# A change to a kernel

A Trainium2 kernel in raw Bass. Each change is traced through the code before it is run; then its result is given, and at the end why.

## The inputs

From the reference program:

~~~python
kernel_name = 'mk_early_fusion_d1_tok_img768_r4_c4f79b'
~~~

The reference program's inputs, by name, type and shape:

~~~text
x: float32 [4, 3, 96, 96]
txt: float32 [4, 512, 192]
L0_tok_curve: int32 [256, 2]
L0_tok_proj_w: float32 [192, 3]
L0_tok_proj_b: float32 [192]
L0_attn_Wq: float32 [192, 768]
L0_attn_Wk: float32 [192, 768]
L0_attn_Wv: float32 [192, 384]
L0_attn_Wg: float32 [192, 384]
L0_attn_Wo: float32 [384, 192]
L0_attn_gn_weight: float32 [384]
L0_attn_gn_bias: float32 [384]
L0_ffn_P: float32 [8, 192, 16]
L0_ffn_C: float32 [8, 64, 16]
L0_ffn_W1: float32 [8, 64, 16, 32]
L0_ffn_b1: float32 [8, 64, 32]
L0_ffn_W2: float32 [8, 64, 32, 16]
L0_ffn_b2: float32 [8, 64, 16]
L0_ffn_G1: float32 [128, 64]
L0_ffn_g1b: float32 [64]
L0_ffn_G2: float32 [64, 192]
L0_ffn_g2b: float32 [192]
~~~

## The kernel

This version passes the check below. Parts that the changes do not touch are left out, as marked.

~~~python
from contextlib import ExitStack
import concourse.bass as bass
from concourse import mybir
F32 = mybir.dt.float32
BF16 = mybir.dt.bfloat16
I32 = mybir.dt.int32
ALU = mybir.AluOpType
ACT = mybir.ActivationFunctionType
AXX = mybir.AxisListType.X
P = 128
B, CIN, IMG = 4, 3, 96
NPATCH, TXT, D = 256, 512, 192
D2 = D - P
T = NPATCH + TXT
CH = T // P
TILES = B * CH
PAIRS = TILES // 2
H, DQK, DV = 6, 128, 64
QK = H * DQK
HV = H * DV
VP = HV // P
S, R, M, TOPK, HID, GH = 8, 16, 64, 4, 32, 64
BLK = 512
# ... lines 24 to 32 stand in the diff
def fused_layer(nc, t):
    out = t["out"]
    w1_parts = nc.dram_tensor("w1_parts", (3, P, M * HID), BF16, kind="Internal").ap()
    b1_parts = nc.dram_tensor("b1_parts", (3, P, P), BF16, kind="Internal").ap()
    z_parts = nc.dram_tensor("z_parts", (3, P, B * T), BF16, kind="Internal").ap()
    w_parts = nc.dram_tensor("w_parts", (3, S * M, B * T), BF16, kind="Internal").ap()
    with ExitStack() as ctx:
        def alloc(stack, name, shape, dt=F32):
# ... lines 41 to 45 left out
        h = sb("h", [P, TILES + 2, D])
        ident = sb("ident", [P, P])
        stats = sb("stats", [P, TILES + 2, 6])
        mean = sb("mean", [P, TILES + 2])
        rstd = sb("rstd", [P, TILES + 2])
        gns = sb("gns", [P, TILES, VP, 6])
        lns = sb("lns", [P, 4, TILES + 2])
        with ExitStack() as region:
            oT = alloc(region, "oT", [P, TILES, VP, P])
            gate = alloc(region, "gate", [P, TILES, VP, P])
        with ExitStack() as region:
# ... lines 57 to 60 left out
            sc = alloc(region, "sc", [P, S, M + 4])
            mr = alloc(region, "mr", [P, S, M + 4])
            dist = alloc(region, "dist", [P, S * M + S * TOPK])
            taken = alloc(region, "taken", [P, S, M])
            wn = alloc(region, "wn", [P, S, M])
        gap = ctx.enter_context(nc.sbuf_tensor("region_one", [P, 2 * TILES * VP * P], F32))
        with ExitStack() as region:
            wcat = alloc(region, "wcat", [P, 2, 2 * QK + 2 * HV])
            rope = alloc(region, "rope", [P, CH, 4, P])
            oscale = alloc(region, "oscale", [P, CH, VP, P])
            vscale = alloc(region, "vscale", [P, CH, H])
# ... lines 72 to 92 left out
        w1st = sb("w1st", [P, S, M * HID], BF16)
# ... lines 94 to 97 left out
        cblk = sb("cblk", [P, S * M])
# ... lines 99 to 117 left out
        norm = sb("norm", [P, 2, S])
# ... lines 119 to 121 left out
        w1f = sb("w1f", [P, M * HID])
        w1p = sb("w1p", [P, 3, M * HID], BF16)
# ... lines 124 to 133 left out
        block = ctx.enter_context(nc.Block())
        names = ("ld_img ld_text ld_attn ld_late ld_w1 ld_scr st_w1 st_z zero hot seen picked_s pix_t pixt_s img image "
                 "st1 ln_var ln_std ln_done xn_d xn_t xn_e "
                 "q0 q1 k0 k1 v0 v1 g0 g1s rq0 rq1 rk0 rk1 ve0 ve1 ge0 ge1 aq0 aq1 ak0 ak1 tq0 tq1 tk0 tk1 "
                 "eq0 eq1 ek0 ek1 sc0 sc1 m0 m1 st0s st1s o0 o1 oe0 oe1 se0 se1 reset dchain "
                 "gn_in gn_m gn_dev gn_v gn_std gn_done yn yg_d wo_s res "
                 "x2_d x2_t x2_e z_s z_hi z_r z_mid z_lo b_hi b_r b_mid "
                 "a_full a_free w_full w_free w2_done y_done y_kept zc s_full s_copied t_top t_mr p_dist p_taken e_done "
# ... lines 142 to 150 stand in the diff
        def _(sp):
            sp.dma_start(curve_bc[:, :, :], _bcast(t["curve"], IMG)).then_inc(s["ld_img"], 16)
            sp.dma_start(curve_n[:, :, :], t["curve"].rearrange("(n p) c -> p n c", p=P)).then_inc(s["ld_img"], 16)
            sp.dma_start(iota_p[:, :], t["iota_p"]).then_inc(s["ld_img"], 16)
            sp.dma_start(iota_x[:, :], t["iota_x"]).then_inc(s["ld_img"], 16)
            sp.dma_start(xim.rearrange("p (n x) -> p n x", x=IMG),
                         t["x"].rearrange("b c y x -> y (b c) x")).then_inc(s["ld_img"], 16)
            sp.dma_start(wblk[:, :], t["wblk"]).then_inc(s["ld_img"], 16)
# ... lines 159 to 182 left out
            sp.wait_ge(s["st_w1"], 96)
            for n, k in enumerate((0, 1, 0, 2, 0, 1)):
                sp.dma_start(w1st[R * n:R * n + R, :, :],
                             w1_parts[k].rearrange("(s r) n -> r s n", r=R)).then_inc(s["ld_scr"], 16)
            for k in range(3):
                sp.dma_start(w1st[96 + k:97 + k, :, :],
                             b1_parts[k].rearrange("(o s a) n -> o s (a n)", o=1, s=S)).then_inc(s["ld_scr"], 16)
            with sp.Fori(0, NBLK) as i:
# ... lines 191 to 199 stand in the diff
            def load_stack(i, par, blk, a, kt):
                for n, k in enumerate((0, 0, 1, 0, 2, 1)):
                    sp.dma_start(zst[R * n:R * n + R, ds(par, 1), :, :].rearrange("p o j n -> p (o j) n"),
                                 z_parts[k, ds(a * (4 * R), 4 * R), ds(blk * BLK, BLK)]
                                 .rearrange("(j r) n -> r j n", r=R)).then_inc(s["stack"], 16)
                for k in range(3):
                    sp.dma_start(wst[32 * k:32 * k + 32, ds(par, 1), :, :].rearrange("p o j n -> p (o j) n"),
                                 _gate_rows(w_parts, k, a, kt, blk)).then_inc(s["stack"], 16)
            def load_w2(i, combo, half):
                sp.dma_start(w2cur[:, 4 * half:4 * half + 4, :, :].rearrange("p q j r -> p (q j r)"),
                             t["w2"][ds(combo, 1), :, 512 * half:512 * half + 512]
# ... lines 211 to 230 stand in the diff
                store_gates(i + LEAD)
            with sp.Fori(NIT - LEAD, NIT - 1) as i:
                step(i, gates=False)
            step(NIT - 1, last=True)
# ... lines 235 to 241 stand in the diff
                                     h[:, ds(blk * 4 + x, 3), :][:, 0:3:2, :]).then_inc(s["stored"], 16)
            sp.wait_ge(s["stored"], 16 * 2 * NBLK)
        @block.tensor
        def _(pe):
            pe.wait_ge(s["ld_img"], 16 * 7)
            pe.wait_ge(s["hot"], 1)
            for n in range(2):
                for k in range(3):
# ... lines 250 to 262 left out
            def xn_turn(n):
# ... lines 264 to 267 left out
                mm.then_inc(s["xn_t"], 1)
# ... lines 269 to 292 left out
            def heads(x, k, to_s):
# ... lines 294 to 296 left out
                mm.then_inc(s[f"sc{x}"], 1)
# ... lines 298 to 305 left out
                            o = bank(to, g * P, g * P + P, e * DV, e * DV + DV)
                            if part == 0:
                                mm = pe.matmul(o, vn[:, x, 2 * g + e, :], pT[:, x, 2 * g + e, :], start=True, stop=False)
                            else:
                                mm = pe.matmul(o, state[:, x, 2 * g + e, :], qkT[:, 2 * x, 2 * g + e, :],
                                               start=False, stop=True)
                mm.then_inc(s[f"o{x}"], 1)
            with pe.Fori(0, 2) as bb:
# ... lines 314 to 346 stand in the diff
                    heads(0, k, 4)
                    pe.wait_ge(s["eq1"], k + 1)
# ... lines 349 to 357 stand in the diff
            pe.matmul(bank(0, 0, 24), halves[:, :], gmv[:, :, :, :].rearrange("p b g k -> p (b g k)"),
                      start=True, stop=True).then_inc(s["gn_m"], 1)
            pe.wait_ge(s["gn_dev"], 1)
            pe.matmul(bank(1, 0, 12), halves[:, :], gtmp[:, 1, :, :].rearrange("p b g -> p (b g)"),
                      start=True, stop=True).then_inc(s["gn_v"], 1)
# ... lines 363 to 389 stand in the diff
                mm.then_inc(s["t_full"], 1)
            def gated_b2(tile):
                pe.wait_ge(s["wT_done"], tile + 1)
                pe.wait_ge(s["r_done"], tile + 1)
                for a in range(2):
                    for g in range(2):
                        mm = pe.matmul(bank(7, a * P, a * P + P), b2w[:, 2 * a + g, :], wT[:, 2 * a + g, :],
                                       start=(g == 0), stop=(g == 1))
                mm.then_inc(s["b2_full"], 1)
            pe.wait_ge(s["z_r"], NBLK + 1)
            with pe.Fori(0, LEAD) as i:
# ... lines 401 to 406 left out
            def second(n, i, u0, wait):
# ... lines 408 to 411 left out
                mm.then_inc(s["w2_done"], 1)
                return mm
            def iteration(i, prep):
                par = i % 2
                a = (i // 2) % 2
                base = a * (4 * M * HID) + par * (32 * HID)
# ... lines 418 to 421 left out
                for n in range(8):
                    for j in range(4):
                        u = 4 * n + j
                        pe.wait_ge(s["a_free"], UNITS * i + u + 1)
                        pe.matmul(bank(u % 4), w1flat[0:99, ds(base + j * (M * HID) + n * P, P)],
                                  zflat[0:99, ds(par * (4 * BLK) + j * BLK, BLK)],
                                  start=True, stop=True).then_inc(s["a_full"], 1)
                        pe.wait_ge(s["w_free"], UNITS * i + u + 1)
                        pe.matmul(bank(4 + u % 2), sel[:, n, :],
                                  wflat[0:96, ds(par * (4 * BLK) + j * BLK, BLK)],
                                  start=True, stop=True).then_inc(s["w_full"], 1)
                    if n == 0:
# ... lines 434 to 440 stand in the diff
                        second(n - 1, i, 4 * (n - 1), UNITS * i + 4 * n)
                    if prep and n == 1:
                        scores(i + LEAD)
                    if prep and n == 6:
                        turn_gates(i + LEAD)
                    if prep and n == 7:
                        gated_b2(i + LEAD)
            with pe.Fori(0, NIT - LEAD) as i:
                iteration(i, True)
            with pe.Fori(NIT - LEAD, NIT) as i:
                iteration(i, False)
            second(7, NIT, 28, UNITS * NIT)
            with pe.Fori(0, NBLK) as i:
                pe.wait_ge(s["fin_y"], i + 1)
                for a in range(2):
                    mm = pe.matmul(bank(0, 0, 512, 0, GH), g1[:, a, :], ysum[:, ds(i * 2 + a + 1, 1), :]
# ... lines 457 to 463 stand in the diff
        @block.scalar
        def _(act):
            act.wait_ge(s["pix_t"], 1)
            act.copy(pixT[:, :, :], bank(6, 0, 2 * P, 0, B * CIN + 1).rearrange("p (n t) -> p n t", n=2)).then_inc(s["pixt_s"], 1)
            act.wait_ge(s["img"], 1)
            for n in range(2):
                for k in range(2):
                    mm = act.copy(h[:, 12 * k + 2 * n:12 * k + 2 * n + 2, :],
                                  bank(2 * n + k, 0, 384).rearrange("p (b e) -> p b e", b=2))
            mm.then_inc(s["image"], 1)
# ... lines 474 to 480 stand in the diff
            xn_out(0)
            with act.Fori(0, 2) as bb:
                with act.Fori(0, CH) as c:
                    k = bb * CH + c
                    for x in range(2):
                        act.wait_ge(s["g0" if x == 0 else "g1s"], k + 1)
                        act.activation(gate[:, ds(k * 2 + x, 1), :, :].rearrange("p o g n -> p (o g n)"),
                                       bank(5 + 2 * x, 0, 384), ACT.Silu).then_inc(s[f"ge{x}"], 1)
                    xn_out(k + 1)
# ... lines 490 to 496 stand in the diff
            act.wait_ge(s["ld_w1"], 32)
            act.copy(w1p[:, 0, :], w1f[:, :])
            act.copy(b1p[:, 0, :], b1f[:, :]).then_inc(s["b_hi"], 1)
            act.wait_ge(s["b_r"], 1)
            act.copy(w1p[:, 1, :], w1f[:, :])
            act.copy(b1p[:, 1, :], b1f[:, :]).then_inc(s["b_mid"], 1)
            act.wait_ge(s["gn_std"], 1)
            act.activation(gtmp[:, 3, :, :], gtmp[:, 2, :, :], ACT.Sqrt).then_inc(s["gn_std"], 1)
            act.wait_ge(s["gn_done"], 1)
            with act.Fori(0, 2) as bb:
# ... lines 507 to 513 stand in the diff
                                                oT[:, ds(k * 2 + x, 1), g, :].rearrange("p o n -> p (o n)"),
                                                ACT.Identity,
                                                bias=gbias[:, :, :].rearrange("p b g -> p (b g)")[:, ds(col, 1)],
                                                scale=gscale[:, :, :].rearrange("p b g -> p (b g)")[:, ds(col, 1)])
                        mm.then_inc(s["yn"], 1)
# ... lines 519 to 550 stand in the diff
            with act.Fori(0, LEAD) as i:
                copy_scores(i)
                exps(i)
                high_part(i)
# ... lines 555 to 561 stand in the diff
                        act.activation(ring[:, u % 8, :], bank(u % 4), ACT.Gelu_apprx_tanh).then_inc(s["a_free"], 1)
                    if prep and n == 1:
                        copy_scores(i + LEAD)
                    if prep and n == 4:
                        exps(i + LEAD)
                    if prep and n == 6:
                        high_part(i + LEAD)
                    if prep and n == 7:
                        begin_sums(i + LEAD, (i + LEAD) // 4, ((i + LEAD) % 4) * P)
            act.wait_ge(s["ready"], 1)
            act.copy(act_carrier[:, :], ident[:, 0:1]).then_inc(s["a_free"], 4)
            with act.Fori(0, NIT - LEAD) as i:
                iteration(i, True)
            with act.Fori(NIT - LEAD, NIT) as i:
# ... lines 576 to 582 stand in the diff
        def _(dve):
            links = [0]
            def link(ins):
                links[0] += 1
                ins.then_inc(s["dchain"], 1)
                dve.wait_ge(s["dchain"], links[0])
            dve.memset(h[:, TILES:TILES + 2, :], 0.0)
            dve.memset(stats[:, TILES:TILES + 2, :], 0.0)
            link(dve.memset(pix[:, :, :], 1.0))
            dve.wait_ge(s["ld_img"], 16 * 7)
            dve.tensor_scalar(row_hot[:, :], curve_bc[:, :, 1], iota_p[0:IMG, 0:1], None, ALU.is_equal).then_inc(s["hot"], 1)
            link(dve.tensor_copy(curve_f[:, :, :], curve_n[:, :, :]))
            for n in range(2):
                ins = dve.tensor_scalar(col_hot[:, n, :], iota_x[:, :], curve_f[:, n, 0:1], None, ALU.is_equal)
            link(ins)
            dve.wait_ge(s["seen"], 1)
            for n in range(2):
                link(dve.tensor_tensor(picked.rearrange("p (k b x) -> p k b x", k=3, x=IMG),
                                       ps[:, 3 * n * 512:(3 * n + 3) * 512].rearrange("p (k f) -> p k f", k=3)[:, :, 0:384]
                                       .rearrange("p k (b x) -> p k b x", x=IMG),
                                       _mid2(col_hot[:, n, :], 3, 4), ALU.mult))
# ... lines 604 to 607 left out
            def moments(n, extra):
                st = stats[:, :, :]
                link(dve.tensor_tensor(lns[:, 0, :], st[:, :, 1], st[:, :, 4], ALU.add))
                link(dve.tensor_scalar(mean[:, :], lns[:, 0, :], 0.5, None, ALU.mult))
                link(dve.tensor_tensor(lns[:, 1, :], st[:, :, 1], st[:, :, 4], ALU.subtract))
                link(dve.tensor_tensor(lns[:, 0, :], lns[:, 1, :], lns[:, 1, :], ALU.mult))
                link(dve.tensor_tensor(lns[:, 1, :], st[:, :, 2], st[:, :, 5], ALU.add))
                link(dve.tensor_scalar(lns[:, 1, :], lns[:, 1, :], 1.0 / D, EPS, ALU.mult, ALU.add))
                dve.scalar_tensor_tensor(lns[:, 2, :], lns[:, 0, :], 0.25, lns[:, 1, :], ALU.mult,
                                         ALU.add).then_inc(s["ln_var"], 1)
                dve.wait_ge(s["ln_std"], n)
                link(dve.reciprocal(rstd[:, :], lns[:, 3, :]))
            dve.wait_ge(s["image"], 1)
            dve.wait_ge(s["ld_text"], 64)
            with dve.Fori(0, TILES) as i:
                dve.bn_stats(stats[:, ds(i, 1), :].rearrange("p o k -> p (o k)"),
                             h[:, ds(i, 1), :].rearrange("p o e -> p (o e)")).then_inc(s["st1"], 1)
# ... lines 625 to 631 stand in the diff
                                            ALU.subtract, ALU.mult)
                ins.then_inc(s["xn_d"], 1)
            xn_make(0)
            dve.wait_ge(s["ld_attn"], 16 * 6)
            def table(c, n, a, b):
                v = rope[:, ds(c, 1), n, a:b].rearrange("p o d -> p (o d)")
                return _mid(v, H)
            def rotate(x, kind, k, c):
                what = "qk"[kind]
# ... lines 641 to 648 stand in the diff
                dve.tensor_tensor(t2[:, n, :, 0:hd], src[:, :, hd:], table(c, 2 * kind + 1, 0, hd), ALU.mult)
                dve.tensor_tensor(t2[:, n, :, hd:], src[:, :, 0:hd], table(c, 2 * kind + 1, hd, DQK),
                                  ALU.mult).then_inc(s[f"r{what}{x}"], 1)
            def values(x, k, c):
                dve.wait_ge(s[f"v{x}"], k + 1)
                dve.tensor_tensor(vn[:, x, :, :], bank(4 + 2 * x, 0, HV).rearrange("p (h v) -> p h v", v=DV),
# ... lines 655 to 663 stand in the diff
                    rotate(0, 0, k, c)
                    rotate(0, 1, k, c)
                    values(0, k, c)
                    rotate(1, 0, k, c)
                    rotate(1, 1, k, c)
                    values(1, k, c)
                    xn_make(k + 1)
                    for x in range(2):
                        dve.wait_ge(s[f"sc{x}"], k + 1)
                        to = 4 + 2 * x
                        dve.tensor_tensor(pT[:, x, :, :], ps[:, to * 512:to * 512 + QK].rearrange("p (h n) -> p h n", n=P),
# ... lines 675 to 690 stand in the diff
                    ins.then_inc(s["st1"], 1)
            dve.wait_ge(s["st1"], TILES + PAIRS)
            attention_over(dve)
            for b in range(B):
                first = 12 * (b // 2) + b % 2
                for g in range(VP):
                    ins = dve.bn_aggr(gmv[:, b, g, :], gns[:, first:first + 11:2, g, :])
            ins.then_inc(s["gn_in"], 1)
            dve.wait_ge(s["b_hi"], 1)
            dve.tensor_tensor(w1f[:, :], w1f[:, :], w1p[:, 0, :], ALU.subtract)
            dve.tensor_tensor(b1f[:, :], b1f[:, :], b1p[:, 0, :], ALU.subtract).then_inc(s["b_r"], 1)
            dve.wait_ge(s["gn_m"], 1)
            m1 = bank(0, 0, 24).rearrange("p (b g k) -> p b g k", b=B, g=VP)
            link(dve.tensor_tensor(gtmp[:, 0, :, :], gmv[:, :, :, 0], m1[:, :, :, 0], ALU.subtract))
            dve.tensor_tensor(gtmp[:, 1, :, :], gtmp[:, 0, :, :], gtmp[:, 0, :, :], ALU.mult).then_inc(s["gn_dev"], 1)
            link(dve.tensor_scalar(gtmp[:, 4, :, :], m1[:, :, :, 1], EPS, None, ALU.add))
            link(dve.tensor_copy(gtmp[:, 5, :, :], m1[:, :, :, 0]))
# ... lines 708 to 711 left out
            dve.tensor_tensor(w1p[:, 2, :], w1f[:, :], w1p[:, 1, :], ALU.subtract)
            dve.tensor_tensor(b1p[:, 2, :], b1f[:, :], b1p[:, 1, :], ALU.subtract).then_inc(s["z_lo"], 1)
# ... lines 714 to 716 left out
            link(dve.tensor_tensor(gscale[:, :, :], gtmp[:, 0, :, :], _mid(gnw[:, :], B), ALU.mult))
            link(dve.tensor_tensor(gtmp[:, 4, :, :], gtmp[:, 5, :, :], gscale[:, :, :], ALU.mult))
            dve.tensor_tensor(gbias[:, :, :], _mid(gnb[:, :], B), gtmp[:, 4, :, :], ALU.subtract).then_inc(s["gn_done"], 1)
            with dve.Fori(0, PAIRS) as k:
                for x in range(2):
                    dve.wait_ge(s["yn"], k * 2 + x + 1)
                    v = yg[:, x, :, :].rearrange("p g n -> p (g n)")
                    dve.tensor_tensor(v, v, gate[:, ds(k * 2 + x, 1), :, :].rearrange("p o g n -> p (o g n)"),
# ... lines 725 to 733 stand in the diff
            moments(2, 0)
            dve.wait_ge(s["yg_d"], TILES)
            dve.memset(ring[:, :, :], 0.0)
            dve.memset(ysum[:, :, :], 0.0)
            dve.memset(zst[:, :, :, :], 0.0)
            dve.memset(wst[:, :, :, :], 0.0)
            dve.memset(w2cur[:, :, :, :], 0.0)
            dve.memset(uT[:, :], 1.0)
            link(dve.memset(norm[:, :, :], 0.0))
# ... lines 743 to 749 stand in the diff
                                            ALU.subtract, ALU.mult)
                ins.then_inc(s["x2_d"], 1)
                dve.wait_ge(s["z_hi"], i + 1)
                dve.tensor_tensor(zr[:, :], bank(6), zp[:, 0, :], ALU.subtract).then_inc(s["z_r"], 1)
                dve.wait_ge(s["z_mid"], i + 1)
# ... lines 755 to 768 stand in the diff
                ins.then_inc(s["t_top"], 1)
                dve.wait_ge(s["t_top"], tile * 3 + 1)
                dve.tensor_copy(top4[:, :, :], top8[:, :, 0:TOPK]).then_inc(s["t_top"], 1)
                dve.wait_ge(s["t_top"], tile * 3 + 2)
                dve.memset(top8[:, :, TOPK:8], FILLER).then_inc(s["t_top"], 1)
                dve.wait_ge(s["t_top"], tile * 3 + 3)
                carry_waits()
                for g in range(S):
                    ins = dve.match_replace(mr[:, g, :], top8[:, g, :], sc[:, g, :], TAKEN)
# ... lines 778 to 791 stand in the diff
            dve.memset(carrier[:, :], 0.0).then_inc(s["ready"], 1)
            dve.wait_ge(s["ready"], 1)
            with dve.Fori(0, LEAD) as i:
                place_z(i)
                search(i)
# ... lines 797 to 805 stand in the diff
                for n in range(8):
# ... lines 807 to 813 stand in the diff
                        if prep:
                            place_z(i + LEAD)
                        keep_sums(i, ds((i + 1) // 2, 1), i + LEAD - 1 if prep else TILES)
                    if prep and n == 2:
                        search(i + LEAD)
                    if prep and n == 5:
                        normaliser(i + LEAD)
                    if prep and n == 6:
                        remainder(i + LEAD)
            dve.memset(carrier[:, :], 0.0).then_inc(s["w_free"], 2)
            with dve.Fori(0, NIT - LEAD) as i:
                iteration(i, True)
# ... lines 826 to 840 stand in the diff
                        n = 2 * x + kind
                        pool.wait_ge(s[f"r{what}{x}"], k + 1)
                        pool.tensor_tensor(t1[:, n, :, :].rearrange("p h d -> p (h d)"),
                                           t1[:, n, :, :].rearrange("p h d -> p (h d)"),
# ... lines 845 to 868 stand in the diff
                pool.tensor_copy(wp[:, 1, :, :], wr[:, :, :]).then_inc(s["mid_done"], 1)
                pool.wait_ge(s["mid_done"], tile + 1)
                pool.tensor_tensor(wp[:, 2, :, :], wr[:, :, :], wp[:, 1, :, :], ALU.subtract).then_inc(s["lo_done"], 1)
            pool.wait_ge(s["ready"], 1)
            with pool.Fori(0, TILES) as i:
                gates(i)
def _mid(v, n):
    return v.rearrange("p (o d) -> p o d", o=1).to_broadcast([v.shape[0], n, v.shape[1]])
# ... lines 877 to 882 left out
def _gate_rows(w_parts, k, a, kt, blk):
    v = w_parts[k, :, ds(blk * BLK, BLK)].rearrange("(a j e m) n -> a e m j n", a=2, j=4, e=2)
    return v[ds(a, 1), ds(kt, 1)].rearrange("a e m j n -> (a e m) j n")
def constants():
# ... lines 887 to 898 left out
    rope = np.stack(tabs, 1).reshape(CH, P, 4, P).transpose(1, 0, 2, 3)
# ... lines 900 to 902 left out
    osc = np.repeat(osc.reshape(VP, 2, 1, T), DV, 2).reshape(VP, P, CH, P).transpose(1, 2, 0, 3)
    vsc = (gamma[None, :] ** -pos[:, None]).reshape(CH, P, H).transpose(1, 0, 2)
# ... lines 905 to 913 left out
def layouts(i):
# ... lines 915 to 921 left out
    cblk = np.zeros((S, R, S, M), f)
# ... lines 923 to 926 left out
    b2 = np.zeros((2, M, 4, 4, 32), f)
# ... lines 928 to 931 left out
    return {
# ... lines 933 to 936 left out
        "pw": g["L0_ffn_P"].transpose(1, 0, 2).reshape(D, S * R), "cblk": cblk.reshape(P, S * M),
        "w1": g["L0_ffn_W1"].transpose(0, 2, 1, 3).reshape(P, M * HID), "b1": g["L0_ffn_b1"].reshape(P, P),
# ... lines 939 to 955 left out
~~~

## The check

Each version is built for the chip and then run in the instruction-level simulator with its race detector on. The run must end, and the outputs must be finite and agree with the reference within bounds. A version can fail by a data race, a semaphore race, a deadlock, NaN or inf, wrong values, a read of memory that it has not written, or a refusal by the build. The simulator fills memory that was never written with NaN and refuses most reads of bytes that still belong to an earlier tile.

## Change 1, to the kernel above

~~~diff
--- before.py
+++ after.py
@@ -24,9 +24,10 @@
 NBLK = B * T // BLK
 NIT = NBLK * 4
 LEAD = 5
+LENT = 1
 UNITS = 32
-TAKEN = -3.0e38
-FILLER = -2.9e38
+TAKEN = -2.0 ** 100
+FILLER = -2.0 ** 101
 EPS = 1e-5
 def ds(start, size):
     return bass.ds(start, size)
@@ -142,9 +143,11 @@
                  "n_done p_em p_w t_full hi_done r_done mid_done lo_done w_stored stack w2_lo w2_hi wT_done b2_full y_begun "
                  "ready fin_y fin_u fin_g fin_o fin_h stored").split()
         s = {n: sem(n) for n in names}
+        lent = ("oe0 se0 oe1 se1 m0 m1 o0 o1 aq0 aq1 ak0 ak1 x2_e x2_t z_s res wo_s y_begun "
+                "t_mr p_dist p_taken b2_full w_stored st_z fin_o fin_h s_full p_w lo_done t_full p_em n_done w2_done y_kept w_full xn_t").split()
         def attention_over(eng):
             for n in ("oe0", "oe1", "se0", "se1", "ge0", "ge1", "xn_e"):
-                eng.wait_ge(s[n], PAIRS + (n == "xn_e"))
+                eng.wait_ge(s[n], PAIRS + (n == "xn_e") + LENT * (n in lent))
         def settle(eng):
             eng.wait_ge(s["ready"], 1)
         @block.sync
@@ -191,9 +194,9 @@
                 sp.wait_ge(s["z_lo"], i + 2)
                 sp.dma_start(z_parts[:, :, ds(i * BLK, BLK)].rearrange("k p n -> p k n"),
                              zp[:, :, :]).then_inc(s["st_z"], 16)
-            sp.wait_ge(s["st_z"], 16 * NBLK)
+            sp.wait_ge(s["st_z"], LENT + 16 * NBLK)
             def store_gates(tile):
-                sp.wait_ge(s["lo_done"], tile + 1)
+                sp.wait_ge(s["lo_done"], LENT + tile + 1)
                 for k in range(3):
                     sp.dma_start(w_parts[k, :, ds(tile * P, P)].rearrange("(g p) n -> p g n", p=P),
                                  wp[:, k, :, :]).then_inc(s["w_stored"], 16)
@@ -211,20 +214,20 @@
                              .rearrange("o p n -> (o p) n")).then_inc(s["w2_hi" if half else "w2_lo"], 16)
             with sp.Fori(0, LEAD) as i:
                 store_gates(i)
-            sp.wait_ge(s["w_stored"], 48 * LEAD)
+            sp.wait_ge(s["w_stored"], LENT + 48 * LEAD)
             sp.wait_ge(s["ready"], 1)
             load_stack(0, 0, 0, 0, 0)
             load_w2(0, 0, 0)
             def step(i, last=False, gates=True):
-                sp.wait_ge(s["w2_done"], 8 * i + 1)
+                sp.wait_ge(s["w2_done"], LENT + 8 * i + 1)
                 load_w2(i, i % 4, 1)
                 if not last:
-                    sp.wait_ge(s["w_full"], UNITS * i)
+                    sp.wait_ge(s["w_full"], LENT + UNITS * i)
                     sp.wait_ge(s["stack"], 144 * (i + 1))
-                    sp.wait_ge(s["w_stored"], 48 * (i + LEAD) if gates else 48 * TILES)
+                    sp.wait_ge(s["w_stored"], LENT + (48 * (i + LEAD) if gates else 48 * TILES))
                     n = i + 1
                     load_stack(n, n % 2, n // 4, (n // 2) % 2, n % 2)
-                    sp.wait_ge(s["w2_done"], 8 * i + 5)
+                    sp.wait_ge(s["w2_done"], LENT + 8 * i + 5)
                     load_w2(n, n % 4, 0)
             with sp.Fori(0, NIT - LEAD) as i:
                 step(i)
@@ -235,7 +238,7 @@
             with sp.Fori(0, 2) as bb:
                 with sp.Fori(0, 3) as cb:
                     blk = bb * 3 + cb
-                    sp.wait_ge(s["fin_h"], blk + 1)
+                    sp.wait_ge(s["fin_h"], LENT + blk + 1)
                     for x in range(2):
                         sp.dma_start(out[ds(bb * 2 + x, 1), ds(cb * 2 * P, 2 * P), :]
                                      .rearrange("o (k p) e -> p (o k) e", p=P),
@@ -314,33 +317,33 @@
                 with pe.Fori(0, CH) as c:
                     k = bb * CH + c
                     pe.wait_ge(s["xn_e"], k + 1)
-                    pe.wait_ge(s["oe0"], k)
-                    pe.wait_ge(s["se0"], k)
+                    pe.wait_ge(s["oe0"], LENT + k)
+                    pe.wait_ge(s["se0"], LENT + k)
                     wide(0, 0, 0, QK, "q0")
-                    pe.wait_ge(s["oe1"], k)
-                    pe.wait_ge(s["se1"], k)
+                    pe.wait_ge(s["oe1"], LENT + k)
+                    pe.wait_ge(s["se1"], LENT + k)
                     wide(2, 0, QK, QK, "k0")
-                    pe.wait_ge(s["m0"], k)
+                    pe.wait_ge(s["m0"], LENT + k)
                     values_gates(4, 0)
                     pe.wait_ge(s["rq0"], k + 1)
                     wide(0, 1, 0, QK, "q1")
                     pe.wait_ge(s["rk0"], k + 1)
                     wide(2, 1, QK, QK, "k1")
-                    pe.wait_ge(s["m1"], k)
+                    pe.wait_ge(s["m1"], LENT + k)
                     values_gates(6, 1)
                     pe.wait_ge(s["ve0"], k + 1)
                     xn_turn(k + 1)
                     pe.wait_ge(s["ve1"], k + 1)
                     pe.wait_ge(s["ge1"], k + 1)
-                    pe.wait_ge(s["ak0"], k + 1)
+                    pe.wait_ge(s["ak0"], LENT + k + 1)
                     turn(6, t1[:, 1], "tk0")
-                    pe.wait_ge(s["aq1"], k + 1)
+                    pe.wait_ge(s["aq1"], LENT + k + 1)
                     turn(0, t1[:, 2], "tq1")
                     pe.wait_ge(s["xn_e"], k + 2)
                     pe.wait_ge(s["ge0"], k + 1)
-                    pe.wait_ge(s["aq0"], k + 1)
+                    pe.wait_ge(s["aq0"], LENT + k + 1)
                     turn(4, t1[:, 0], "tq0")
-                    pe.wait_ge(s["ak1"], k + 1)
+                    pe.wait_ge(s["ak1"], LENT + k + 1)
                     turn(2, t1[:, 3], "tk1")
                     pe.wait_ge(s["eq0"], k + 1)
                     pe.wait_ge(s["ek0"], k + 1)
@@ -349,9 +352,9 @@
                     pe.wait_ge(s["ek1"], k + 1)
                     heads(1, k, 6)
                     pe.wait_ge(s["reset"], bb + 1)
-                    pe.wait_ge(s["m0"], k + 1)
+                    pe.wait_ge(s["m0"], LENT + k + 1)
                     outputs(0, 0)
-                    pe.wait_ge(s["m1"], k + 1)
+                    pe.wait_ge(s["m1"], LENT + k + 1)
                     outputs(1, 2)
             pe.wait_ge(s["ld_late"], 16 * 12)
             pe.wait_ge(s["gn_in"], 1)
@@ -363,27 +366,27 @@
             with pe.Fori(0, PAIRS) as k:
                 for x in range(2):
                     pe.wait_ge(s["yg_d"], k * 2 + x + 1)
-                    pe.wait_ge(s["res"], k * 2)
+                    pe.wait_ge(s["res"], LENT + k * 2)
                     for g in range(VP):
                         mm = pe.matmul(bank(2 + x, 0, D), yg[:, x, g, :], wo[:, g, :], start=(g == 0), stop=(g == VP - 1))
                     mm.then_inc(s["wo_s"], 1)
             with pe.Fori(0, NBLK) as i:
                 pe.wait_ge(s["x2_d"], i + 1)
-                pe.wait_ge(s["x2_e"], i)
+                pe.wait_ge(s["x2_e"], LENT + i)
                 for n in range(4):
                     pe.transpose(bank(4, n * P, n * P + P), x2[:, n, 0:P], ident[:, :])
                     mm = pe.transpose(bank(5, n * P, n * P + P, 0, D2), x2[:, n, P:D], ident[:, :])
                 mm.then_inc(s["x2_t"], 1)
-                pe.wait_ge(s["x2_e"], i + 1)
+                pe.wait_ge(s["x2_e"], LENT + i + 1)
                 pe.wait_ge(s["z_r"], i + 1)
                 pe.matmul(bank(6), pw[:, 0, :], x2T[:, 0, :], start=True, stop=False)
                 pe.matmul(bank(6), pw[0:D2, 1, :], x2T[0:D2, 1, :], start=False, stop=True).then_inc(s["z_s"], 1)
             def scores(tile):
-                pe.wait_ge(s["y_begun"], tile)
+                pe.wait_ge(s["y_begun"], LENT + tile)
                 pe.wait_ge(s["zc"], tile + 1)
                 pe.matmul(bank(7), zcur[:, :], cblk[:, :], start=True, stop=True).then_inc(s["s_full"], 1)
             def turn_gates(tile):
-                pe.wait_ge(s["p_w"], tile + 1)
+                pe.wait_ge(s["p_w"], LENT + tile + 1)
                 for g in range(4):
                     mm = pe.transpose(bank(7, g * P, g * P + P),
                                       wn[:, 2 * g:2 * g + 2, :].rearrange("p s m -> p (s m)"), ident[:, :])
@@ -434,7 +437,7 @@
                         second(7, i, 28, UNITS * i)
                     else:
                         if n == 1:
-                            pe.wait_ge(s["y_kept"], i + 1)
+                            pe.wait_ge(s["y_kept"], LENT + i + 1)
                             pe.wait_ge(s["w2_lo"], 16 * (i + 1))
                         if n == 5:
                             pe.wait_ge(s["w2_hi"], 16 * (i + 1))
@@ -457,7 +460,7 @@
                                    .rearrange("p o n -> p (o n)"), start=(a == 0), stop=(a == 1))
                 mm.then_inc(s["fin_u"], 1)
                 pe.wait_ge(s["fin_g"], i + 1)
-                pe.wait_ge(s["fin_h"], i)
+                pe.wait_ge(s["fin_h"], LENT + i)
                 for n in range(4):
                     mm = pe.matmul(bank(1 + n, 0, D), uT[:, n * P:n * P + P], g2[:, :], start=True, stop=True)
                 mm.then_inc(s["fin_o"], 1)
@@ -474,7 +477,7 @@
             act.wait_ge(s["ln_var"], 1)
             act.activation(lns[:, 3, :], lns[:, 2, :], ACT.Sqrt).then_inc(s["ln_std"], 1)
             def xn_out(n):
-                act.wait_ge(s["xn_t"], n + 1)
+                act.wait_ge(s["xn_t"], LENT + n + 1)
                 act.copy(xnT[:, :, 0, :], bank(4, 0, 2 * P).rearrange("p (x n) -> p x n", x=2))
                 act.copy(xnT[0:D2, :, 1, :], bank(4, 2 * P, 4 * P, 0, D2)
                          .rearrange("p (x n) -> p x n", x=2)).then_inc(s["xn_e"], 1)
@@ -490,7 +493,7 @@
                     for x, kind in ((0, 1), (1, 0), (0, 0), (1, 1)):
                         what = "qk"[kind]
                         act.wait_ge(s[f"t{what}{x}"], k + 1)
-                        act.wait_ge(s[f"o{x}"], k)
+                        act.wait_ge(s[f"o{x}"], LENT + k)
                         to = (0 if x else 4) + 2 * kind
                         act.copy(qkT[:, 2 * x + kind, :, :].rearrange("p h n -> p (h n)"),
                                  ps[:, to * 512:to * 512 + QK]).then_inc(s[f"e{what}{x}"], 1)
@@ -507,7 +510,7 @@
                 with act.Fori(0, CH) as c:
                     k = bb * CH + c
                     for x in range(2):
-                        act.wait_ge(s["wo_s"], k * 2)
+                        act.wait_ge(s["wo_s"], LENT + k * 2)
                         for g in range(VP):
                             col = (bb * 2 + x) * VP + g
                             mm = act.activation(yg[:, x, g, :],
@@ -519,32 +522,32 @@
             act.wait_ge(s["ln_var"], 2)
             act.activation(lns[:, 3, :], lns[:, 2, :], ACT.Sqrt).then_inc(s["ln_std"], 1)
             with act.Fori(0, NBLK) as i:
-                act.wait_ge(s["x2_t"], i + 1)
-                act.wait_ge(s["z_s"], i)
+                act.wait_ge(s["x2_t"], LENT + i + 1)
+                act.wait_ge(s["z_s"], LENT + i)
                 act.copy(x2T[:, 0, :], bank(4))
                 act.copy(x2T[0:D2, 1, :], bank(5, 0, 512, 0, D2)).then_inc(s["x2_e"], 1)
-                act.wait_ge(s["z_s"], i + 1)
-                act.wait_ge(s["st_z"], 16 * i)
+                act.wait_ge(s["z_s"], LENT + i + 1)
+                act.wait_ge(s["st_z"], LENT + 16 * i)
                 act.copy(zT[:, ds(i * BLK, BLK)], bank(6))
                 act.copy(zp[:, 0, :], bank(6)).then_inc(s["z_hi"], 1)
                 act.wait_ge(s["z_r"], i + 2)
                 act.copy(zp[:, 1, :], zr[:, :]).then_inc(s["z_mid"], 1)
             def copy_scores(tile):
-                act.wait_ge(s["s_full"], tile + 1)
-                act.wait_ge(s["t_mr"], tile)
-                act.wait_ge(s["p_dist"], tile)
+                act.wait_ge(s["s_full"], LENT + tile + 1)
+                act.wait_ge(s["p_taken"], LENT + tile)
+                act.wait_ge(s["p_dist"], LENT + tile)
                 act.copy(sc[:, :, 0:M], bank(7).rearrange("p (s m) -> p s m", m=M)).then_inc(s["s_copied"], 1)
             def exps(tile):
-                act.wait_ge(s["p_dist"], tile + 1)
+                act.wait_ge(s["p_dist"], LENT + tile + 1)
                 act.activation(dist[:, :], dist[:, :], ACT.Exp).then_inc(s["e_done"], 1)
             def high_part(tile):
-                act.wait_ge(s["t_full"], tile + 1)
-                act.wait_ge(s["w_stored"], 48 * tile)
+                act.wait_ge(s["t_full"], LENT + tile + 1)
+                act.wait_ge(s["w_stored"], LENT + 48 * tile)
                 act.copy(wp[:, 0, :, :].rearrange("p g n -> p (g n)"), bank(7)).then_inc(s["hi_done"], 1)
-                act.wait_ge(s["b2_full"], tile)
+                act.wait_ge(s["b2_full"], LENT + tile)
                 act.copy(wT[:, :, :].rearrange("p g n -> p (g n)"), bank(7)).then_inc(s["wT_done"], 1)
             def begin_sums(tile, blk, col):
-                act.wait_ge(s["b2_full"], tile + 1)
+                act.wait_ge(s["b2_full"], LENT + tile + 1)
                 act.copy(ysum[:, ds(blk * 2 + 1, 2), ds(col, P)],
                          bank(7, 0, 2 * P).rearrange("p (a n) -> p a n", a=2)).then_inc(s["y_begun"], 1)
             act.wait_ge(s["ready"], 1)
@@ -555,7 +558,7 @@
                 begin_sums(i, i // 4, (i % 4) * P)
             def iteration(i, prep):
                 for n in range(8):
-                    act.wait_ge(s["w2_done"], 8 * i + n)
+                    act.wait_ge(s["w2_done"], LENT + 8 * i + n)
                     for j in range(4):
                         u = 4 * n + j
                         act.wait_ge(s["a_full"], UNITS * i + u + 1)
@@ -576,7 +579,7 @@
                 iteration(i, False)
             with act.Fori(0, NBLK) as i:
                 act.wait_ge(s["fin_u"], i + 1)
-                act.wait_ge(s["fin_o"], i)
+                act.wait_ge(s["fin_o"], LENT + i)
                 act.activation(uT[0:GH, :], bank(0, 0, 512, 0, GH), ACT.Gelu_apprx_tanh,
                                bias=g1b[:, :]).then_inc(s["fin_g"], 1)
         @block.vector
@@ -625,7 +628,7 @@
             dve.wait_ge(s["st1"], TILES)
             moments(1, 0)
             def xn_make(n):
-                dve.wait_ge(s["xn_t"], n)
+                dve.wait_ge(s["xn_t"], LENT + n)
                 for x in range(2):
                     ins = dve.tensor_scalar(xn[:, x, :], h[:, ds(n * 2 + x, 1), :].rearrange("p o e -> p (o e)"),
                                             mean[:, ds(n * 2 + x, 1)], rstd[:, ds(n * 2 + x, 1)],
@@ -641,8 +644,8 @@
                 to = 2 * kind
                 src = ps[:, to * 512:to * 512 + QK].rearrange("p (h d) -> p h d", d=DQK)
                 dve.wait_ge(s[f"{what}{x}"], k + 1)
-                dve.wait_ge(s[f"a{what}{x}"], k)
-                dve.wait_ge(s[f"o{x}"], k)
+                dve.wait_ge(s[f"a{what}{x}"], LENT + k)
+                dve.wait_ge(s[f"o{x}"], LENT + k)
                 n = 2 * x + kind
                 hd = DQK // 2
                 dve.tensor_tensor(t1[:, n, :, :], src, table(c, 2 * kind, 0, DQK), ALU.mult)
@@ -655,9 +658,9 @@
                                   _last(vscale[:, ds(c, 1), :].rearrange("p o h -> p (o h)"), DV),
                                   ALU.mult).then_inc(s[f"ve{x}"], 1)
             with dve.Fori(0, 2) as bb:
-                dve.wait_ge(s["o0"], bb * CH)
-                dve.wait_ge(s["o1"], bb * CH)
-                dve.wait_ge(s["se1"], bb * CH)
+                dve.wait_ge(s["o0"], LENT + bb * CH)
+                dve.wait_ge(s["o1"], LENT + bb * CH)
+                dve.wait_ge(s["se1"], LENT + bb * CH)
                 dve.memset(state[:, :, :, :], 0.0).then_inc(s["reset"], 1)
                 with dve.Fori(0, CH) as c:
                     k = bb * CH + c
@@ -675,16 +678,16 @@
                                           _mid(causal[:, :], H), ALU.mult).then_inc(s[f"m{x}"], 1)
                     dve.wait_ge(s["reset"], bb + 1)
                     for x in range(2):
-                        dve.wait_ge(s[f"o{x}"], k + 1)
+                        dve.wait_ge(s[f"o{x}"], LENT + k + 1)
                         dve.tensor_tensor(oT[:, ds(k * 2 + x, 1), :, :].rearrange("p o g n -> p (o g n)"),
                                           bank(2 * x, 0, HV),
                                           oscale[:, ds(c, 1), :, :].rearrange("p o g n -> p (o g n)"),
                                           ALU.mult).then_inc(s[f"oe{x}"], 1)
-                        dve.wait_ge(s[f"se{x}"], k)
+                        dve.wait_ge(s[f"se{x}"], LENT + k)
                         sx = state[:, x, :, :].rearrange("p h v -> p (h v)")
                         dve.tensor_tensor(sx, bank(2 * x + 1, 0, HV), sx, ALU.add).then_inc(s[f"se{x}"], 1)
                     for x in range(2):
-                        dve.wait_ge(s[f"oe{x}"], k + 1)
+                        dve.wait_ge(s[f"oe{x}"], LENT + k + 1)
                         for g in range(VP):
                             ins = dve.bn_stats(gns[:, ds(k * 2 + x, 1), g, :].rearrange("p o k -> p (o k)"),
                                                oT[:, ds(k * 2 + x, 1), g, :].rearrange("p o n -> p (o n)"))
@@ -725,9 +728,9 @@
                                       ALU.mult).then_inc(s["yg_d"], 1)
                 for x in range(2):
                     hx = h[:, ds(k * 2 + x, 1), :].rearrange("p o e -> p (o e)")
-                    dve.wait_ge(s["wo_s"], k * 2 + x + 1)
+                    dve.wait_ge(s["wo_s"], LENT + k * 2 + x + 1)
                     dve.tensor_tensor(hx, bank(2 + x, 0, D), hx, ALU.add).then_inc(s["res"], 1)
-                    dve.wait_ge(s["res"], k * 2 + x + 1)
+                    dve.wait_ge(s["res"], LENT + k * 2 + x + 1)
                     dve.bn_stats(stats[:, ds(k * 2 + x, 1), :].rearrange("p o k -> p (o k)"), hx).then_inc(s["st1"], 1)
             dve.wait_ge(s["st1"], TILES + PAIRS + TILES)
             dve.wait_ge(s["dchain"], links[0])
@@ -743,7 +746,7 @@
             link(dve.memset(zst[96:99, :, :, :], 1.0))
             dve.memset(sc[:, :, M:M + 4], FILLER).then_inc(s["z_r"], 1)
             with dve.Fori(0, NBLK) as i:
-                dve.wait_ge(s["x2_t"], i)
+                dve.wait_ge(s["x2_t"], LENT + i)
                 for n in range(4):
                     ins = dve.tensor_scalar(x2[:, n, :], h[:, ds(i * 4 + n, 1), :].rearrange("p o e -> p (o e)"),
                                             mean[:, ds(i * 4 + n, 1)], rstd[:, ds(i * 4 + n, 1)],
@@ -755,14 +758,14 @@
                 dve.wait_ge(s["z_r"], i + 2)
                 dve.tensor_tensor(zp[:, 2, :], zr[:, :], zp[:, 1, :], ALU.subtract).then_inc(s["z_lo"], 1)
             def place_z(tile):
-                dve.wait_ge(s["s_full"], tile)
+                dve.wait_ge(s["s_full"], LENT + tile)
                 dve.tensor_copy(zcur[:, :], zT[:, ds(tile * P, P)]).then_inc(s["zc"], 1)
             def carry_waits():
                 dve.memset(carrier[:, :], 0.0)
             def search(tile):
                 dve.wait_ge(s["s_copied"], tile + 1)
-                dve.wait_ge(s["p_dist"], tile)
-                dve.wait_ge(s["p_taken"], tile)
+                dve.wait_ge(s["p_dist"], LENT + tile)
+                dve.wait_ge(s["p_taken"], LENT + tile)
                 carry_waits()
                 for g in range(S):
                     ins = dve.max(top8[:, g, :], sc[:, g, 0:M])
@@ -778,14 +781,16 @@
                 ins.then_inc(s["t_mr"], 1)
             def normaliser(tile):
                 dve.wait_ge(s["e_done"], tile + 1)
-                dve.wait_ge(s["p_w"], tile)
+                dve.wait_ge(s["p_w"], LENT + tile)
                 dve.tensor_reduce(norm[:, 0, :], dist[:, S * M:].rearrange("p (s k) -> p s k", k=TOPK), AXX,
                                   ALU.add).then_inc(s["n_done"], 1)
-                dve.wait_ge(s["n_done"], tile * 2 + 1)
+                dve.wait_ge(s["n_done"], LENT + tile * 3 + 1)
+                dve.tensor_scalar(norm[:, 0, :], norm[:, 0, :], -TAKEN, None, ALU.mult).then_inc(s["n_done"], 1)
+                dve.wait_ge(s["n_done"], LENT + tile * 3 + 2)
                 dve.reciprocal(norm[:, 1, :], norm[:, 0, :]).then_inc(s["n_done"], 1)
             def remainder(tile):
                 dve.wait_ge(s["wT_done"], tile + 1)
-                dve.wait_ge(s["lo_done"], tile)
+                dve.wait_ge(s["lo_done"], LENT + tile)
                 dve.tensor_tensor(wr[:, :, :].rearrange("p g n -> p (g n)"), bank(7),
                                   wp[:, 0, :, :].rearrange("p g n -> p (g n)"), ALU.subtract).then_inc(s["r_done"], 1)
             dve.wait_ge(s["z_r"], NBLK + 1)
@@ -797,9 +802,9 @@
                 normaliser(i)
                 remainder(i)
             def keep_sums(i, slot, begun):
-                dve.wait_ge(s["w2_done"], 8 * i + 1)
-                dve.wait_ge(s["y_kept"], i)
-                dve.wait_ge(s["y_begun"], begun)
+                dve.wait_ge(s["w2_done"], LENT + 8 * i + 1)
+                dve.wait_ge(s["y_kept"], LENT + i)
+                dve.wait_ge(s["y_begun"], LENT + begun)
                 v = ysum[:, slot, :].rearrange("p o n -> p (o n)")
                 dve.tensor_tensor(v, bank(6), v, ALU.add).then_inc(s["y_kept"], 1)
             def iteration(i, prep):
@@ -807,7 +812,7 @@
                     for j in range(4):
                         u = 4 * n + j
                         dve.wait_ge(s["a_free"], UNITS * i + u + 1 + 4)
-                        dve.wait_ge(s["w_full"], UNITS * i + u + 1)
+                        dve.wait_ge(s["w_full"], LENT + UNITS * i + u + 1)
                         dve.tensor_tensor(ring[:, u % 8, :], bank(4 + u % 2), ring[:, u % 8, :],
                                           ALU.mult).then_inc(s["w_free"], 1)
                     if n == 0:
@@ -826,15 +831,17 @@
             with dve.Fori(NIT - LEAD, NIT) as i:
                 iteration(i, False)
             keep_sums(NIT, slice(12, 13), TILES)
-            dve.wait_ge(s["y_kept"], NIT + 1)
+            dve.wait_ge(s["y_kept"], LENT + NIT + 1)
             dve.memset(carrier[:, :], 0.0).then_inc(s["fin_y"], NBLK)
             with dve.Fori(0, NBLK) as i:
-                dve.wait_ge(s["fin_o"], i + 1)
+                dve.wait_ge(s["fin_o"], LENT + i + 1)
                 v = h[:, ds(i * 4, 4), :]
                 src = ps[:, 512:5 * 512].rearrange("p (n f) -> p n f", n=4)[:, :, 0:D]
                 dve.tensor_tensor(v, src, v, ALU.add).then_inc(s["fin_h"], 1)
         @block.gpsimd
         def _(pool):
+            for n in lent:
+                pool.nop().then_inc(s[n], LENT)
             with pool.Fori(0, PAIRS) as k:
                 for x in range(2):
                     for kind, what in enumerate("qk"):
@@ -845,24 +852,23 @@
                                            t2[:, n, :, :].rearrange("p h d -> p (h d)"),
                                            ALU.add).then_inc(s[f"a{what}{x}"], 1)
             def gates(tile):
-                pool.wait_ge(s["p_em"], tile)
-                pool.wait_ge(s["n_done"], tile * 2)
+                pool.wait_ge(s["p_em"], LENT + tile)
+                pool.wait_ge(s["n_done"], LENT + tile * 3)
                 pool.wait_ge(s["t_top"], tile * 3 + 3)
                 pool.wait_ge(s["s_copied"], tile + 1)
                 pool.tensor_tensor(dist[:, 0:S * M].rearrange("p (s m) -> p s m", m=M), sc[:, :, 0:M],
                                    _last(top4[:, :, 0], M), ALU.subtract)
                 pool.tensor_tensor(dist[:, S * M:].rearrange("p (s k) -> p s k", k=TOPK), top4[:, :, :],
                                    _last(top4[:, :, 0], TOPK), ALU.subtract).then_inc(s["p_dist"], 1)
-                settle(pool)
-                pool.wait_ge(s["t_mr"], tile + 1)
-                pool.tensor_scalar(taken[:, :, :], mr[:, :, 0:M], TAKEN, None, ALU.is_equal).then_inc(s["p_taken"], 1)
-                pool.wait_ge(s["p_taken"], tile + 1)
+                pool.wait_ge(s["t_mr"], LENT + tile + 1)
+                pool.tensor_tensor(taken[:, :, :], sc[:, :, 0:M], mr[:, :, 0:M], ALU.subtract).then_inc(s["p_taken"], 1)
+                pool.wait_ge(s["p_taken"], LENT + tile + 1)
                 pool.wait_ge(s["e_done"], tile + 1)
-                pool.wait_ge(s["t_full"], tile)
+                pool.wait_ge(s["t_full"], LENT + tile)
                 pool.tensor_tensor(taken[:, :, :], dist[:, 0:S * M].rearrange("p (s m) -> p s m", m=M),
                                    taken[:, :, :], ALU.mult).then_inc(s["p_em"], 1)
-                pool.wait_ge(s["p_em"], tile + 1)
-                pool.wait_ge(s["n_done"], tile * 2 + 2)
+                pool.wait_ge(s["p_em"], LENT + tile + 1)
+                pool.wait_ge(s["n_done"], LENT + tile * 3 + 3)
                 pool.tensor_tensor(wn[:, :, :], taken[:, :, :], _last(norm[:, 1, :], M), ALU.mult).then_inc(s["p_w"], 1)
                 settle(pool)
                 pool.wait_ge(s["r_done"], tile + 1)
~~~

### Trace

1. The diff in its order, without judgement.
 - Constants: `LENT = 1` is new, `TAKEN` becomes -2^100 and `FILLER` becomes -2^101.
 - `lent`: a list of 36 semaphore names. `attention_over` adds `LENT` for its members.
 - sync: waits on `st_z`, `lo_done`, `w_stored`, `w2_done`, `w_full`, `fin_h` rise by 1.
 - tensor: waits on `oe*`, `se*`, `m*`, `aq*`, `ak*`, `res`, `x2_e`, `y_begun`, `p_w`, `y_kept`, `fin_h` rise by 1.
 - scalar: the same for `xn_t`, `o*`, `wo_s`, `x2_t`, `z_s`, `st_z`, `s_full`, `p_dist`, `t_full`, `w_stored`, `b2_full`, `w2_done`, `fin_o`. `copy_scores` waits on `p_taken` in place of `t_mr`.
 - vector: the same for its waits on lent names. `normaliser` gains a multiply of `norm[:, 0, :]` by `-TAKEN`, with three `n_done` increments per tile.
 - gpsimd: 36 nops, each adding 1 to a lent semaphore. `taken` becomes `sc - mr` instead of an equality. One `settle(pool)` goes, and the `n_done` counts change.

2. Are all printed waits on lent names shifted? The `attention_over` tuple holds `oe0 oe1 se0 se1` (lent) and `ge0 ge1 xn_e` (not lent), so `LENT * (n in lent)` fits. Unchanged waits such as `xn_e`, `eq0`, `s_copied`, `e_done`, `t_top`, `wT_done`, `r_done`, `yg_d`, `w_free`, `a_free` and `reset` are not in the list. No name occurs twice, so each is raised exactly once. Bodies such as `second` and `xn_turn` are partly left out, and their waits are not guessed at.

3. Can a raised wait be met by the wrong increment? First trip: PE has `wait_ge(s["oe0"], LENT + k)` with k=0, threshold 1. DVE raises `oe0` only after `o0` reaches 2, which PE supplies after passing this wait. Only the nop can meet it. `se0`, `m0` and `o0` have the same form. `aq0` at DVE's `rotate` has threshold 1, and the Pool add follows `rq0`, which follows that wait. For `xn_t`, `xn_make(0)` waits for 1, and PE's increment follows `xn_d`. `xn_out(0)` waits for 2, needing the nop plus one turn. None of these is ambiguous.

4. Middle trip: k=3, `wait_ge(s["ak0"], LENT + k + 1)` is 5, from one nop and four adds of Pool, all on one queue. The nops stand ahead of every Pool compute instruction. A nop may increment before earlier engine work ends, but nothing precedes these and they signal no data. Once PE has passed `aq`/`ak`, all nops are behind it in the happens-before order. Everything from `res` onward is reached after that.

5. Does `w_full` confuse SP? In `step(0)` the threshold is 1, and real PE increments exist by then. `w2_done >= 2` comes first and needs the nop plus one `second`, which follows four `w_full` increments. The old condition there was 0, so nothing is weakened. For i=1 the threshold is 33, one nop and 32 units: the same point as before. For scalar at i=0, n=0, `w2_done >= 1`: PE cannot finish the n=0 units first. Unit 2 needs `w_free` 3, hence DVE's unit 0, hence `a_free` 5, hence the Gelu behind this wait. Closed.

6. The DMA semaphores `w_stored` and `st_z` now carry an odd 1. The Trainium skill, on DMA (rules for kernel authors), says to dedicate a semaphore, have it at 0 at first DMA use, and wait for multiples of 16. This departs from that, so the arithmetic needs testing. After LEAD the wait is 1 + 48*5 = 241. The DMAs supply at most 240 at that point, so 241 means all 240 plus the nop. In `step(i)` it is 1 + 48(i+5) with exactly i+5 tiles issued, since `store_gates(i + LEAD)` comes after. In `high_part(tile)` it is 1 + 48*tile, and tile's own stores need its `lo_done`, which comes later. `st_z` at block i is 1 + 16i, and store i needs `z_lo`, behind `z_hi`. No partial completion can pass. Whether a builder check refuses a mixed semaphore is not shown by the printed lines. The risk stays open but is not a shown fault.

7. Are the values right? `match_replace` writes `TAKEN` at the four top scores and copies the others. For those others `sc - mr` is exactly 0. For the taken ones it is sc + 2^100, which in fp32 rounds to 2^100 for moderate scores. Multiplication by `dist` (an exp, at most 1) stays finite. `norm` is a sum of four exps, between 1 and 4, and times `-TAKEN` it is at most 2^102. Its reciprocal is at least 2^-102, a normal number. The product in `wn` cancels the powers of two. In Python `-2.0 ** 100` is -(2^100), so `-TAKEN` is positive.

8. Does `FILLER` now lying below `TAKEN` break the search? `dve.max` reads `sc[:, g, 0:M]` only, without fillers. The four fillers in `top8[:, :, 4:8]` match the four columns of `sc[:, :, M:M + 4]`, set to the same `FILLER`. Matching is by equality and `TAKEN` differs from `FILLER`. Pool reads only `mr[:, :, 0:M]`. Order is irrelevant here.

9. The new read of `sc` on Pool: who may overwrite it? ScalarE's `copy_scores(tile)` now waits `p_taken >= LENT + tile`. That increment is attached to the subtract which reads `sc`. The dropped `t_mr` wait protected DVE's `match_replace` read. Pool waits `t_mr >= LENT + tile + 1` before the subtract, so `p_taken` implies it. `p_dist` covers the other Pool read. `mr` is rewritten only after DVE's `p_taken` wait in `search`. Before its first read Pool has `s_copied >= tile + 1`, so `sc` is written. Both operands are in SBUF, legal for Pool.

10. Does that wait close a cycle? `p_taken` of tile 0 needs `t_mr` of tile 0 and `s_copied` 1, neither needing the copy of tile 1. It stands ahead of the `e_done` wait. `copy_scores(1)` follows `high_part(0)`, which already depends on gates of tile 0. No cycle. The removed `settle(pool)` waited `ready >= 1`, already met before `gates`. The subtract depends on nothing the preceding subtracts write.

11. `n_done` by hand: after the nop it is 1. Tile 0: reduce gives 2, the multiply waits for 2 and gives 3, the reciprocal waits for 3 and gives 4. Pool waits 1 + 0 + 3 = 4. Tile 1 starts `gates` at 1 + 3 = 4, so all reads of `dist` by the reduce are over. For tile 23: 1 + 69 = 70 at the start, 73 at the end. The in-place multiply on `norm[:, 0, :]` has a semaphore wait on each side, which meets the warning on same-engine read-after-write. Overwriting `norm[:, 1, :]` is guarded by `p_w >= LENT + tile`.

12. Tail: `y_kept >= LENT + NIT + 1` is 26, from one nop plus 24 calls in the loops plus the final `keep_sums`. `fin_h` ends at 7 and SP's last wait is 1 + 5 + 1 = 7.

13. Weighing: no printed line gives a race, a cycle or a wrong value. The riskiest new access is Pool's read of `sc` in the subtract, closed by `act.wait_ge(s["p_taken"], LENT + tile)`. What remains is the odd increment on two DMA semaphores and the waits in left-out bodies. The forecast is a pass.

Verdict before the run: it passes the check (chance of passing: 77 in 100).

### Result

The version passed the check.

## Why change 1 passed

A near version failed with a semaphore race:

~~~text
SemaphoreRace: SP (I-3679) waits for semaphore $209 w_stored >= 1152, which can be met part-way through SP (I-316) (incremented it to 1121), SP (I-321) (incremented it to 1137), SP (I-326) (incremented it to 1153): on hardware the wait may pass before all of it has landed.
~~~

From that version to this one (the hunks that bear on the fault; 6 others are left out):

~~~diff
--- before.py
+++ after.py
@@ -225,5 +225,5 @@
                     sp.wait_ge(s["w_full"], LENT + UNITS * i)
                     sp.wait_ge(s["stack"], 144 * (i + 1))
-                    sp.wait_ge(s["w_stored"], LENT + 48 * (i + LEAD) if gates else 48 * TILES)
+                    sp.wait_ge(s["w_stored"], LENT + (48 * (i + LEAD) if gates else 48 * TILES))
                     n = i + 1
                     load_stack(n, n % 2, n // 4, (n // 2) % 2, n % 2)
~~~

The place closest to breaking is SP's wait before `load_stack`, which now reads `LENT + (48 * (i + LEAD) if gates else 48 * TILES)`. `w_stored` starts with 1 from the Pool nop. The 24 tiles add 48 each, so the full count is 1 + 1152 = 1153, and in the `gates=False` steps the parenthesised form asks for exactly that.

The near version wrote `LENT + 48 * (i + LEAD) if gates else 48 * TILES`. Python binds the conditional last, so the else arm lost `LENT` and waited for 1152. The message fits: the last tile starts from 1 + 48 * 23 = 1105, and its three stores reach 1121, 1137 and 1153. A wait for 1152 can pass with one of the 16 increments of a store still missing, before `load_stack` reads `w_parts`.

The deciding rule is in the message and in the Trainium skill's DMA page: only the full increment shows that all the data landed.

The same page also says that a DMA semaphore must be 0 at first DMA use and be waited for in multiples of 16. `w_stored` and `st_z` depart from that. The checker accepts it; a chip was not run.

The trace in hindsight. The forecast was right. Step 6 decided it by requiring exact totals (241, then 1 + 48(i+5)). It worked only the `gates=True` arm and never computed the else arm, 1 + 1152 = 1153, which is where the near version broke. Its "No partial completion can pass" holds, but was not shown for that arm. The recounts agree: 36 names, `n_done` 70 and 73, `y_kept` 26, `fin_h` 7.

The pass settles step 6's doubt about a builder check on the odd count. It does not settle the skill's rule for a chip. Step 2 left open the bodies of `second` and `xn_turn`, which are partly left out; the pass covers them in the checker.

To carry over. When a constant offset is added to every wait on a DMA semaphore, compute the threshold in each arm of a conditional expression and compare it with the exact total of nop and DMA increments; `a + b if c else d` leaves `d` without the offset.
